# GroupNorm plus eight-head attention block over 16 images: split-float32r matmuls, a five-engine software pipeline with hand-written semaphores, weight and residual rings

A Trainium2 kernel in raw Bass, reviewed for correctness before it was run.

## The reference

~~~python
import numpy as np
import jax
import jax.numpy as jnp
def _softmax(x, axis=-1):
    return jax.nn.softmax(x, axis=axis)
def _gelu(x):
    return jax.nn.gelu(x, approximate=True)
def _silu(x):
    return jax.nn.silu(x)
def _sigmoid(x):
    return jax.nn.sigmoid(x)
def _layernorm(x, axis=-1, eps=1e-5):
    m = jnp.mean(x, axis=axis, keepdims=True)
    v = jnp.var(x, axis=axis, keepdims=True)
    return (x - m) / jnp.sqrt(v + eps)
def _scatter_add(tgt, idx, src, axis=0):
    return tgt.at[idx].add(src)
def _segment_sum(src, seg, n):
    return jax.ops.segment_sum(src, seg, n)
kernel_name = 'mk_conv_seq_d1_conv_nchw512_b19259'
def setup_inputs(seed: int = 0):
    np.random.seed(seed)
    _w = jnp.asarray
    def _rec_inputs():
        import jax
        import jax.numpy as jnp
        _gk = jax.random.key(seed)
        x = 7.22e-05 + 1 * jax.random.normal(jax.random.fold_in(_gk, 1), (16, 512, 32, 32), jnp.float32)
        return x
    x = _rec_inputs()
    def _L0_conv_setup():
        import jax, jax.numpy as jnp
        import numpy as np
        C = 512
        NUM_HEADS = 8
        HEAD_DIM = C // NUM_HEADS
        GROUPS = 32
        EPS = 1e-05
        def _group_norm(x, w, b):
            N, Cc, H, W = x.shape
            xg = x.reshape(N, GROUPS, Cc // GROUPS, H, W)
            mean = xg.mean(axis=(2, 3, 4), keepdims=True)
            var = xg.var(axis=(2, 3, 4), keepdims=True)
            xg = (xg - mean) * jax.lax.rsqrt(var + EPS)
            return xg.reshape(N, Cc, H, W) * w[None, :, None, None] + b[None, :, None, None]
        key = jax.random.key(seed)
        ks = jax.random.split(key, 7)
        N, H, W = (16, 32, 32)
        x = jax.random.normal(ks[0], (N, C, H, W), dtype=jnp.float32)
        norm_w = jax.random.normal(ks[1], (C,), dtype=jnp.float32) * 0.02 + 1.0
        norm_b = jax.random.normal(ks[2], (C,), dtype=jnp.float32) * 0.02
        qkv_w = jax.random.normal(ks[3], (3 * C, C), dtype=jnp.float32) * (1.0 / np.sqrt(C))
        qkv_b = jax.random.normal(ks[4], (3 * C,), dtype=jnp.float32) * 0.02
        proj_w = jax.random.normal(ks[5], (C, C), dtype=jnp.float32) * (1.0 / np.sqrt(C))
        proj_b = jax.random.normal(ks[6], (C,), dtype=jnp.float32) * 0.02
        return {'x': x, 'norm_w': norm_w, 'norm_b': norm_b, 'qkv_w': qkv_w, 'qkv_b': qkv_b, 'proj_w': proj_w, 'proj_b': proj_b}
    _L0_conv_all = _L0_conv_setup()
    _L0_conv_in = {k: v for k, v in _L0_conv_all.items() if k in ('norm_w', 'norm_b', 'qkv_w', 'qkv_b', 'proj_w', 'proj_b', )}
    del _L0_conv_all
    return {
        "x": x,
        "L0_conv_norm_w": _L0_conv_in["norm_w"],
        "L0_conv_norm_b": _L0_conv_in["norm_b"],
        "L0_conv_qkv_w": _L0_conv_in["qkv_w"],
        "L0_conv_qkv_b": _L0_conv_in["qkv_b"],
        "L0_conv_proj_w": _L0_conv_in["proj_w"],
        "L0_conv_proj_b": _L0_conv_in["proj_b"],
    }
def reference(x, L0_conv_norm_w, L0_conv_norm_b, L0_conv_qkv_w, L0_conv_qkv_b, L0_conv_proj_w, L0_conv_proj_b):
    import jax
    import jax.numpy as jnp
    def _L0_conv_ref(x, norm_w, norm_b, qkv_w, qkv_b, proj_w, proj_b):
        import jax, jax.numpy as jnp
        import numpy as np
        C = 512
        NUM_HEADS = 8
        HEAD_DIM = C // NUM_HEADS
        GROUPS = 32
        EPS = 1e-05
        def _group_norm(x, w, b):
            N, Cc, H, W = x.shape
            xg = x.reshape(N, GROUPS, Cc // GROUPS, H, W)
            mean = xg.mean(axis=(2, 3, 4), keepdims=True)
            var = xg.var(axis=(2, 3, 4), keepdims=True)
            xg = (xg - mean) * jax.lax.rsqrt(var + EPS)
            return xg.reshape(N, Cc, H, W) * w[None, :, None, None] + b[None, :, None, None]
        N, Cc, H, W = x.shape
        S = H * W
        h = _group_norm(x, norm_w, norm_b)
        qkv = jnp.einsum('nchw,oc->nohw', h, qkv_w) + qkv_b[None, :, None, None]
        q, k, v = jnp.split(qkv, 3, axis=1)
        q = q.reshape(N, NUM_HEADS, HEAD_DIM, S)
        k = k.reshape(N, NUM_HEADS, HEAD_DIM, S)
        v = v.reshape(N, NUM_HEADS, HEAD_DIM, S)
        scale = HEAD_DIM ** (-0.5)
        attn = jnp.einsum('nhds,nhdt->nhst', q, k) * scale
        attn = jax.nn.softmax(attn, axis=-1)
        out = jnp.einsum('nhst,nhdt->nhds', attn, v)
        out = out.reshape(N, Cc, H, W)
        out = jnp.einsum('nchw,oc->nohw', out, proj_w) + proj_b[None, :, None, None]
        return out + x
    def _gn(v, G=32, eps=1e-5):
        B_, C_, H_, W_ = v.shape
        g = v.reshape(B_, G, C_ // G, H_, W_)
        m = jnp.mean(g, axis=(2, 3, 4), keepdims=True)
        s = jnp.var(g, axis=(2, 3, 4), keepdims=True)
        return ((g - m) / jnp.sqrt(s + eps)).reshape(v.shape)
    def _ln_c(v, eps=1e-6):
        m = jnp.mean(v, axis=1, keepdims=True)
        s = jnp.var(v, axis=1, keepdims=True)
        return (v - m) / jnp.sqrt(s + eps)
    def _ln_t(v, eps=1e-5):
        m = jnp.mean(v, axis=-1, keepdims=True)
        s = jnp.var(v, axis=-1, keepdims=True)
        return (v - m) / jnp.sqrt(s + eps)
    def _to_tokens(v):
        B_, C_, H_, W_ = v.shape
        return v.reshape(B_, C_, H_ * W_).transpose(0, 2, 1)
    def _from_tokens(t, like):
        B_, C_, H_, W_ = like.shape
        return t.transpose(0, 2, 1).reshape(B_, C_, H_, W_)
    x = _L0_conv_ref(x, L0_conv_norm_w, L0_conv_norm_b, L0_conv_qkv_w, L0_conv_qkv_b, L0_conv_proj_w, L0_conv_proj_b)
    return x
_drawn_inputs = setup_inputs
def setup_inputs(seed=0):
    import zlib
    import numpy as np
    out = dict(_drawn_inputs(seed))
    spreads = {}
    factors = {'L0_conv_norm_w': 8.0,
     'L0_conv_qkv_b': 2.894,
     'L0_conv_proj_b': 21.776,
     'L0_conv_norm_b': 2.891}
    for name, (base, spread) in spreads.items():
        noise = np.random.default_rng([zlib.crc32(name.encode()), seed]).standard_normal(out[name].shape)
        drawn = base * np.exp(spread * noise) if base else spread * noise
        out[name] = jnp.asarray(drawn.astype(out[name].dtype))
    for name, factor in factors.items():
        out[name] = (out[name] * factor).astype(out[name].dtype)
    return out
~~~

## The kernel

A first version; none has passed the check yet.

The kernel runs group norm, QKV projection, softmax attention, output projection and the residual add for 16 images in one raw program. Each operand of the QKV, score, PV and projection matmuls is split into high and low float32r parts so that float32r passes reach near-fp32 accuracy. Work is cut into 16 tile slots per head pair: the next pair's QKV chunks, the previous image's projection and the next image's norm fill the gaps between score, transpose and PV steps. Weights are pre-split into DRAM scratch and streamed through a four-slot ring, while SP prefetches residual tiles two slots ahead and stores results one slot behind.

~~~python
from contextlib import ExitStack
import concourse.bass as bass
from concourse import mybir
N_IMG, C, S = 16, 512, 1024
HEADS, D = 8, 64
P128 = 128
KT = C // P128
PAIRS = HEADS // 2
ST = S // P128
TILES = 2 * ST
GRP = 8
GW = 256
HALF = 512
EPS = 1e-5
SCALE = D ** -0.5
CHUNKS = 6
PROJ = 2 * KT
WRING = 4
LAST = N_IMG - 1
QKV_SLOTS = [[1, 2, 3, 4, 5, 6], [1, 3, 5, 7, 9, 11], [1, 2, 3, 4, 5, 6], [2, 4, 6, 8, 10, 12]]
VT_SLOT = [11, 13, 8, 14]
PROJ_SLOTS = [7, 8, 9, 10, 12, 13, 14, 15]
STAT_SLOTS = [0, 2, 4, 6]
GN_MEAN_SLOT, GN_VAR_SLOT = 8, 10
NORM_SLOTS = [7, 9, 11, 13]
def qkv_chunk_at(p, slot, has_next):
    if p == PAIRS - 1 and not has_next:
        return None
    return QKV_SLOTS[p].index(slot) if slot in QKV_SLOTS[p] else None
def proj_chunk_at(p, slot, has_prev):
    return PROJ_SLOTS.index(slot) if p == 0 and has_prev and slot in PROJ_SLOTS else None
def vt_at(p, slot, has_next):
    return slot == VT_SLOT[p] and (p < PAIRS - 1 or has_next)
def block_list(has_prev, has_next):
    out = []
    for p in range(PAIRS):
        if p < PAIRS - 1 or has_next:
            out += [("qkv", p + 1, t) for t in range(3)]
        if p == 0 and has_prev:
            out += [("proj", m) for m in range(KT)]
    return out
def block_use(n, local):
    if isinstance(n, int) and n == 0:
        u = 3 + local
        return u % WRING, u // WRING + 1
    return (local - 1) % WRING, n * 4 + ((local - 1) // WRING + 1)
def build(nc, x, wqkvT, bqkv, wpT, bp, gnw, gnb, ident_in, avg_in, out):
    fp32, f32r = mybir.dt.float32, mybir.dt.float32r
    ACT = mybir.ActivationFunctionType
    ALU = mybir.AluOpType
    AX = mybir.AxisListType.X
    w_scr = nc.dram_tensor("w_scr", [3 * PAIRS + KT, P128, 2 * KT * P128], fp32, kind="Internal").ap()
    r_scr = nc.dram_tensor("r_scr", [2, 2, S], fp32, kind="Internal").ap()
    with ExitStack() as ctx:
        def sb(name, shape, dt=fp32):
            return ctx.enter_context(nc.sbuf_tensor(name, shape, dt))
        def sem(name):
            return ctx.enter_context(nc.semaphore(name))
        h_hi = sb("h_hi", [P128, KT, S], f32r)
        h_lo = sb("h_lo", [P128, KT, S], f32r)
        w_ring = sb("w_ring", [P128, WRING, 2, KT, P128], f32r)
        Q = sb("Q", [P128, 2, 2, S], f32r)
        K = sb("K", [P128, 2, 2, 2, S], f32r)
        V = sb("V", [P128, 2, ST, 2, 2 * D], f32r)
        pt_hi = sb("pt_hi", [P128, 2, ST, GW], f32r)
        pt_lo = sb("pt_lo", [P128, 2, ST, GW], f32r)
        prob = sb("prob", [P128, 2, S])
        a_hi = sb("a_hi", [P128, KT, S], f32r)
        a_lo = sb("a_lo", [P128, KT, S], f32r)
        x_t = sb("x_t", [P128, 2, S])
        U = sb("U", [P128, 2, S])
        R = sb("R", [P128, S])
        v32 = sb("v32", [P128, S])
        o_tmp = sb("o_tmp", [P128, GW])
        res = sb("res", [P128, 3, HALF])
        ident = sb("ident", [P128, P128])
        avg = sb("avg", [P128, P128])
        b_qkv = sb("b_qkv", [P128, 3 * PAIRS])
        b_p = sb("b_p", [P128, KT])
        gn_w = sb("gn_w", [P128, KT])
        gn_b = sb("gn_b", [P128, KT])
        nmax = sb("nmax", [P128, 2])
        rsum = sb("rsum", [P128, 2, TILES])
        rcp = sb("rcp", [P128, TILES])
        rT = sb("rT", [TILES, P128])
        bn6 = sb("bn6", [P128, 2, 6])
        mv = sb("mv", [P128, KT, 2])
        gmean = sb("gmean", [P128, KT])
        gdev = sb("gdev", [P128, KT])
        gvar = sb("gvar", [P128, KT])
        grs = sb("grs", [P128, KT])
        m_half = sb("m_half", [P128, KT])
        gn_a = sb("gn_a", [P128, KT])
        gn_c = sb("gn_c", [P128, KT])
        ps_s = ctx.enter_context(nc.psum_tensor("ps_s", [P128, 2, S], fp32))
        ps_t = ctx.enter_context(nc.psum_tensor("ps_t", [P128, S], fp32))
        ps_o = ctx.enter_context(nc.psum_tensor("ps_o", [P128, HALF], fp32))
        ps_f = ctx.enter_context(nc.psum_tensor("ps_f", [P128, HALF], fp32))
        scores_done = sem("scores_done")
        ptrans_done = sem("ptrans_done")
        pv_done = sem("pv_done")
        qkv_done = sem("qkv_done")
        vtrans_done = sem("vtrans_done")
        proj_done = sem("proj_done")
        rtrans_done = sem("rtrans_done")
        gavg_done = sem("gavg_done")
        exp_done = sem("exp_done")
        pt_hi_done = sem("pt_hi_done")
        qkv_hi_done = sem("qkv_hi_done")
        v_hi_done = sem("v_hi_done")
        o_copy_done = sem("o_copy_done")
        a_hi_done = sem("a_hi_done")
        h_hi_done = sem("h_hi_done")
        w_hi_done = sem("w_hi_done")
        max_done = sem("max_done")
        pt_lo_done = sem("pt_lo_done")
        qk_lo_done = sem("qk_lo_done")
        v_lo_done = sem("v_lo_done")
        o_add_done = sem("o_add_done")
        rcp_done = sem("rcp_done")
        rcopy_done = sem("rcopy_done")
        stat_done = sem("stat_done")
        gn_done = sem("gn_done")
        h32_done = sem("h32_done")
        res_done = sem("res_done")
        w_lo_done = sem("w_lo_done")
        bias_done = sem("bias_done")
        dve_step = sem("dve_step")
        root_done = sem("root_done")
        mul_done = sem("mul_done")
        a_lo_done = sem("a_lo_done")
        h_lo_done = sem("h_lo_done")
        half_set = sem("half_set")
        const_in = sem("const_in")
        w_raw_in = [sem(f"w_raw_in{i}") for i in range(4)]
        w_stored = [sem(f"w_stored{i}") for i in range(WRING)]
        w_in = [sem(f"w_in{i}") for i in range(WRING)]
        k_copied = sem("k_copied")
        x_in = [sem(f"x_in{i}") for i in range(2)]
        r_out = sem("r_out")
        r_in = sem("r_in")
        res_in = [sem(f"res_in{i}") for i in range(3)]
        res_out = [sem(f"res_out{i}") for i in range(3)]
        block = ctx.enter_context(nc.Block())
        def over_images(eng, body):
            body(0, False, True)
            with eng.Fori(1, LAST) as n:
                body(n, True, True)
            body(LAST, True, False)
        def w_block(kind):
            return 3 * (kind[1] % PAIRS) + kind[2] if kind[0] == "qkv" else 3 * PAIRS + kind[1]
        def block_freed(eng, n, kind):
            if kind[0] == "qkv":
                eng.wait_ge(qkv_done, (n * PAIRS + kind[1]) * CHUNKS + 2 * (kind[2] + 1))
            else:
                eng.wait_ge(proj_done, (n - 1) * PROJ + 2 * (kind[1] + 1))
        @block.sync
        def _(sp):
            sp.dma_start(ident[:], ident_in).then_inc(const_in, 16)
            sp.dma_start(avg[:], avg_in).then_inc(const_in, 16)
            sp.dma_start(b_qkv[:], bqkv).then_inc(const_in, 16)
            sp.dma_start(b_p[:], bp).then_inc(const_in, 16)
            sp.dma_start(gn_w[:], gnw).then_inc(const_in, 16)
            sp.dma_start(gn_b[:], gnb).then_inc(const_in, 16)
            def load_x(m, use):
                k, s = use % KT, use % 2
                if use in (0, 1):
                    if not (isinstance(m, int) and m == 0):
                        sp.wait_ge(h_lo_done, KT * m - 1 + use)
                elif use < 6:
                    sp.wait_ge(stat_done, KT * m + use - 1)
                else:
                    sp.wait_ge(h_lo_done, KT * m + use - 5)
                sp.dma_start(x_t[:, s, :], x[m, k * P128:(k + 1) * P128, :]).then_inc(x_in[s], 16)
            def load_w_raw(b):
                p, t = b // 3, b % 3
                if b < 3 * PAIRS:
                    src = wqkvT[:, t * C + p * P128:t * C + (p + 1) * P128]
                else:
                    m = b - 3 * PAIRS
                    src = wpT[:, m * P128:(m + 1) * P128]
                if b >= 4:
                    sp.wait_ge(w_lo_done, b - 3)
                dst = prob[:, (b % 4) // 2, (b % 2) * HALF:(b % 2 + 1) * HALF]
                sp.dma_start(dst.rearrange("p (k o) -> p k o", k=KT),
                             src.rearrange("(k p) o -> p k o", p=P128)).then_inc(w_raw_in[b % 4], 16)
            def store_w(b):
                sp.wait_ge(w_hi_done, b + 1)
                sp.wait_ge(w_lo_done, b + 1)
                sp.dma_start(w_scr[b], w_ring[:, b % WRING].rearrange("p a k o -> p (a k o)").bitcast(fp32)).then_inc(w_stored[b % WRING], 16)
            def load_w(b, slot):
                sp.dma_start(w_ring[:, slot].rearrange("p a k o -> p (a k o)").bitcast(fp32), w_scr[b]).then_inc(w_in[slot], 16)
            def copy_k(P, par, half):
                sp.wait_ge(qk_lo_done, P * 4 + 3 + half)
                cols = slice(half * HALF, (half + 1) * HALF)
                sp.dma_start(K[D:P128, par, 0, :, cols].bitcast(fp32), K[0:D, par, 0, :, cols].bitcast(fp32)).then_inc(k_copied, 16)
                sp.dma_start(K[0:D, par, 1, :, cols].bitcast(fp32), K[D:P128, par, 1, :, cols].bitcast(fp32)).then_inc(k_copied, 16)
            def spread_r(P, par):
                sp.wait_ge(rcopy_done, P + 1)
                sp.dma_start(r_scr[par].rearrange("h (t s) -> (h t) s", s=P128), rT[:]).then_inc(r_out, 16)
                sp.wait_ge(r_out, (P + 1) * 16)
                if not (isinstance(P, int) and P == 0):
                    sp.wait_ge(mul_done, P)
                sp.dma_start(R[0:D, :], r_scr[par, 0:1, :].broadcast_to((D, S))).then_inc(r_in, 16)
                sp.dma_start(R[D:P128, :], r_scr[par, 1:2, :].broadcast_to((D, S))).then_inc(r_in, 16)
            def res_use(m, c):
                return c % 2, m * (PROJ // 2) + c // 2 + 1
            def load_res(m, c):
                s, uses = res_use(m, c)
                if not (isinstance(m, int) and m == 0 and c < 2):
                    sp.wait_ge(res_out[s], (uses - 1) * 16)
                mt, half = c // 2, c % 2
                sp.dma_start(res[:, s, :], x[m, mt * P128:(mt + 1) * P128, half * HALF:(half + 1) * HALF]
                             ).then_inc(res_in[s], 16)
            def store_res(m, c):
                s, _ = res_use(m, c)
                mt, half = c // 2, c % 2
                sp.wait_ge(res_done, m * PROJ + c + 1)
                sp.dma_start(out[m, mt * P128:(mt + 1) * P128, half * HALF:(half + 1) * HALF], res[:, s, :]
                             ).then_inc(res_out[s], 16)
            for b in range(4):
                load_w_raw(b)
            load_x(0, 0)
            load_x(0, 1)
            for b in range(3 * PAIRS + KT):
                store_w(b)
                if b + 4 < 3 * PAIRS + KT:
                    load_w_raw(b + 4)
                if b < 4:
                    load_x(0, b + 2)
            load_x(0, 6)
            load_x(0, 7)
            for s in range(WRING):
                sp.wait_ge(w_stored[s], 16 * (3 * PAIRS + KT) // WRING)
            for b in range(3):
                load_w(b, b)
            copy_k(0, 0, 0)
            copy_k(0, 0, 1)
            def body(n, has_prev, has_next):
                blocks = block_list(has_prev, has_next)
                before = [("qkv", 0, 0), ("qkv", 0, 1), ("qkv", 0, 2)]
                if not (isinstance(n, int) and n == 0):
                    before = [("qkv", -1, 2)] + before
                issued = [0]
                def load_blocks(upto):
                    while issued[0] < min(upto, len(blocks)):
                        local = issued[0]
                        slot, _ = block_use(n, local)
                        prior = (before + blocks)[local + len(before) - WRING] if local + len(before) >= WRING else None
                        if prior is not None:
                            block_freed(sp, n, prior)
                        load_w(w_block(blocks[local]), slot)
                        issued[0] += 1
                for p in range(PAIRS):
                    P = n * PAIRS + p
                    used = 0
                    for i in range(TILES):
                        if p == 0 and i == 0:
                            load_blocks(4 if has_prev else 4)
                        if i == 2 and (p > 0 or has_prev):
                            spread_r(P - 1, (p - 1) % 2)
                        c = qkv_chunk_at(p, i - 1, has_next)
                        if c is not None and c % 2 == 1:
                            load_blocks(issued[0] + 1)
                        c = qkv_chunk_at(p, i - 2, has_next)
                        if c in (2, 3):
                            copy_k(P + 1, (p + 1) % 2, c - 2)
                        c = proj_chunk_at(p, i + 2, has_prev)
                        if c is not None:
                            load_res(n - 1, c)
                        c = proj_chunk_at(p, i - 1, has_prev)
                        if c is not None and c % 2 == 1:
                            load_blocks(issued[0] + 1)
                        c = proj_chunk_at(p, i - 1, has_prev)
                        if c is not None:
                            store_res(n - 1, c)
                        if p == 1 and i == 0 and has_prev:
                            store_res(n - 1, PROJ - 1)
                            load_blocks(issued[0] + 1)
                        if has_next and p == 1 and i + 1 in STAT_SLOTS:
                            load_x(n + 1, STAT_SLOTS.index(i + 1))
                        if has_next and p == 0 and i == TILES - 1:
                            load_x(n + 1, 0)
                        if has_next and p == 2 and i == 0:
                            load_x(n + 1, 4)
                            load_x(n + 1, 5)
                        if has_next and p == 2 and i - 3 in NORM_SLOTS[0:2]:
                            load_x(n + 1, 6 + NORM_SLOTS.index(i - 3))
                load_blocks(len(blocks))
            over_images(sp, body)
            for m in range(KT):
                u = 16 * N_IMG - 4 + m
                if m == 0:
                    block_freed(sp, LAST, ("proj", KT - 1))
                else:
                    block_freed(sp, LAST, ("qkv", 3, m - 1))
                load_w(3 * PAIRS + m, u % WRING)
            spread_r(PAIRS * N_IMG - 1, 1)
            for c in range(PROJ):
                load_res(LAST, c)
                if c >= 1:
                    store_res(LAST, c - 1)
            store_res(LAST, PROJ - 1)
            for s in range(2):
                sp.wait_ge(res_out[s], 16 * N_IMG * PROJ // 2)
        @block.tensor
        def _(pe):
            fill_free = [None]
            def take_fill_bank(freed_by):
                if fill_free[0] is not None:
                    pe.wait_ge(*fill_free[0])
                fill_free[0] = freed_by
            def three_passes(w, hi, lo, cols):
                steps = [(k, wh, mov) for k in range(KT) for wh, mov in ((0, hi), (0, lo), (1, hi))]
                for j, (k, wh, mov) in enumerate(steps):
                    last = nc.tensor.matmul(ps_f[:], w_ring[:, w, wh, k, :], mov[:, k, cols],
                                            start=(j == 0), stop=(j == len(steps) - 1))
                return last
            def qkv_chunk(P, c, ring, loads):
                if c % 2 == 0:
                    pe.wait_ge(w_in[ring], loads * 16)
                half = c % 2
                take_fill_bank((qk_lo_done, P * 4 + c + 1) if c < 4 else (qkv_hi_done, P * CHUNKS + c + 1))
                three_passes(ring, h_hi, h_lo, slice(half * HALF, (half + 1) * HALF)).then_inc(qkv_done, 1)
            def h_ready(m):
                pe.wait_ge(h_hi_done, (m + 1) * KT)
                pe.wait_ge(h_lo_done, (m + 1) * KT)
            def proj_chunk(m, c, ring, loads):
                if c == 0:
                    pe.wait_ge(a_hi_done, (m + 1) * PAIRS)
                    pe.wait_ge(a_lo_done, (m + 1) * PAIRS)
                if c % 2 == 0:
                    pe.wait_ge(w_in[ring], loads * 16)
                half = c % 2
                take_fill_bank((res_done, m * PROJ + c + 1))
                three_passes(ring, a_hi, a_lo, slice(half * HALF, (half + 1) * HALF)).then_inc(proj_done, 1)
            def group_average(m, step, src):
                if step == 0:
                    pe.wait_ge(stat_done, (m + 1) * KT)
                else:
                    pe.wait_ge(gn_done, 2 * m + 1)
                take_fill_bank((gn_done, 2 * m + step + 1))
                nc.tensor.matmul(ps_f[:, 0:KT], avg[:], src, start=True, stop=True).then_inc(gavg_done, 1)
            def transpose_v(P, tiles_before):
                pe.wait_ge(qkv_hi_done, (P + 1) * CHUNKS)
                if tiles_before is not None:
                    pe.wait_ge(pt_lo_done, tiles_before)
                for t in range(ST):
                    last = nc.tensor.transpose(ps_t[:, t * P128:(t + 1) * P128], v32[:, t * P128:(t + 1) * P128], ident[:])
                last.then_inc(vtrans_done, 1)
            def transpose_p(P, i, v_before):
                pe.wait_ge(exp_done, P * TILES + i + 1)
                if v_before is not None:
                    pe.wait_ge(v_lo_done, v_before)
                elif i > 0 or not (isinstance(P, int) and P == 0):
                    pe.wait_ge(pt_lo_done, P * TILES + i)
                for t in range(ST):
                    last = nc.tensor.transpose(ps_t[:, t * P128:(t + 1) * P128], prob[:, i % 2, t * P128:(t + 1) * P128], ident[:])
                last.then_inc(ptrans_done, 1)
            def scores(P, par, i):
                if i == 0:
                    pe.wait_ge(qk_lo_done, (P + 1) * 4)
                    pe.wait_ge(k_copied, (P + 1) * 64)
                hd, t = i // ST, i % ST
                for half in range(2):
                    for hl in range(2):
                        last = nc.tensor.matmul(ps_s[:, i % 2, half * HALF:(half + 1) * HALF],
                                                Q[:, par, hd, t * P128:(t + 1) * P128],
                                                K[:, par, hd, hl, half * HALF:(half + 1) * HALF],
                                                start=(hl == 0), stop=(hl == 1))
                last.then_inc(scores_done, 1)
            def pv_group(P, par, g):
                pe.wait_ge(pt_lo_done, P * TILES + 2 * g + 2)
                if g == 0:
                    pe.wait_ge(v_lo_done, P + 1)
                if g > 0 or not (isinstance(P, int) and P == 0):
                    pe.wait_ge(o_add_done, P * GRP + g)
                for t in range(ST):
                    for j, pt in enumerate((pt_hi, pt_lo)):
                        last = nc.tensor.matmul(ps_o[:, 0:GW], V[:, par, t, g // 4, :], pt[:, g % 2, t, :],
                                                start=(t == 0 and j == 0), stop=(t == ST - 1 and j == 1))
                last.then_inc(pv_done, 1)
            def transpose_r(P):
                pe.wait_ge(rcp_done, P + 1)
                take_fill_bank((rcopy_done, P + 1))
                nc.tensor.transpose(ps_f[0:TILES, 0:P128], rcp[:], ident[:]).then_inc(rtrans_done, 1)
            pe.wait_ge(const_in, 96)
            group_average(0, 0, mv[:, :, 0])
            group_average(0, 1, gvar[:])
            h_ready(0)
            for c in range(CHUNKS):
                qkv_chunk(0, c, c // 2, 1)
            transpose_v(0, None)
            scores(0, 0, 0)
            scores(0, 0, 1)
            def body(n, has_prev, has_next):
                fill_free[0] = (qkv_hi_done, (n * PAIRS + 1) * CHUNKS)
                blocks = block_list(has_prev, has_next)
                for p in range(PAIRS):
                    P = n * PAIRS + p
                    for i in range(TILES):
                        first_tile = p == 0 and i == 0
                        v_before = None
                        if first_tile and isinstance(n, int) and n == 0:
                            v_before = 1
                        elif i == 0 and VT_SLOT[p - 1] == TILES - 1:
                            v_before = P + 1
                        elif i > 0 and vt_at(p, i - 1, has_next):
                            v_before = P + 2
                        transpose_p(P, i, v_before)
                        if i + 2 < TILES:
                            scores(P, p % 2, i + 2)
                        elif p < PAIRS - 1 or has_next:
                            scores(P + 1, (p + 1) % 2, i + 2 - TILES)
                        if i == 0 and (p > 0 or has_prev):
                            transpose_r(P - 1)
                            pv_group(P - 1, (p - 1) % 2, GRP - 1)
                        if i > 0 and i % 2 == 0:
                            pv_group(P, p % 2, i // 2 - 1)
                        c = qkv_chunk_at(p, i, has_next)
                        if c is not None:
                            if p == PAIRS - 1 and c == 0:
                                h_ready(n + 1)
                            ring, loads = block_use(n, blocks.index(("qkv", p + 1, c // 2)))
                            qkv_chunk(P + 1, c, ring, loads)
                        c = proj_chunk_at(p, i, has_prev)
                        if c is not None:
                            ring, loads = block_use(n, blocks.index(("proj", c // 2)))
                            proj_chunk(n - 1, c, ring, loads)
                        if p == 1 and has_next:
                            if i == GN_MEAN_SLOT:
                                group_average(n + 1, 0, mv[:, :, 0])
                            if i == GN_VAR_SLOT:
                                group_average(n + 1, 1, gvar[:])
                        if vt_at(p, i, has_next):
                            transpose_v(P + 1, P * TILES + i + 1)
            over_images(pe, body)
            last_pair = PAIRS * N_IMG - 1
            transpose_r(last_pair)
            pv_group(last_pair, (PAIRS - 1) % 2, GRP - 1)
            for c in range(PROJ):
                u = 16 * N_IMG - 4 + c // 2
                proj_chunk(LAST, c, u % WRING, u // WRING + 1)
        @block.scalar
        def _(act):
            def exp_tile(P, par, i):
                act.wait_ge(max_done, P * TILES + i + 1)
                if i == 0 and not (isinstance(P, int) and P < 2):
                    act.wait_ge(rcp_done, P - 1)
                nc.scalar.activation(prob[:, i % 2, :], ps_s[:, i % 2, :], ACT.Exp, bias=nmax[:, i % 2:i % 2 + 1],
                                     accum_out=rsum[:, par, i:i + 1]).then_inc(exp_done, 1)
            def pt_hi_tile(P, i):
                act.wait_ge(ptrans_done, P * TILES + i + 1)
                g = i // 2
                if i % 2 == 0 and (g >= 2 or not (isinstance(P, int) and P == 0)):
                    act.wait_ge(pv_done, P * GRP + g - 1)
                nc.scalar.copy(pt_hi[:, g % 2, :, (i % 2) * P128:(i % 2 + 1) * P128],
                               ps_t[:].rearrange("p (t s) -> p t s", s=P128)).then_inc(pt_hi_done, 1)
            def qkv_hi(P, par, p, c):
                t, half = c // 2, c % 2
                cols = slice(half * HALF, (half + 1) * HALF)
                act.wait_ge(qkv_done, P * CHUNKS + c + 1)
                b = 3 * p + t
                if t == 2:
                    nc.scalar.activation(v32[:, cols], ps_f[:], ACT.Identity, bias=b_qkv[:, b:b + 1]).then_inc(qkv_hi_done, 1)
                    return
                A = Q[0:D, par, 0, cols] if t == 0 else K[0:D, par, 0, 0, cols]
                B = Q[D:P128, par, 1, cols] if t == 0 else K[D:P128, par, 1, 0, cols]
                nc.scalar.activation(A, ps_f[0:D, :], ACT.Identity, bias=b_qkv[0:D, b:b + 1])
                nc.scalar.activation(B, ps_f[D:P128, :], ACT.Identity, bias=b_qkv[D:P128, b:b + 1]).then_inc(qkv_hi_done, 1)
            def v_hi(P, par):
                act.wait_ge(vtrans_done, P + 1)
                dst = V[:, par].rearrange("p t h c -> p (t h) c")[:, :, 0:D]
                nc.scalar.copy(dst, ps_t[:].rearrange("p (a c) -> p a c", c=D)).then_inc(v_hi_done, 1)
            def o_copy(P, g):
                act.wait_ge(pv_done, P * GRP + g + 1)
                if g // 4 == 0:
                    nc.scalar.copy(o_tmp[0:D, :], ps_o[D:P128, 0:GW]).then_inc(o_copy_done, 1)
                else:
                    nc.scalar.copy(o_tmp[D:P128, :], ps_o[0:D, 0:GW]).then_inc(o_copy_done, 1)
            def a_hi_pair(P, par, p):
                act.wait_ge(mul_done, P + 1)
                if p == 0 and not (isinstance(P, int) and P == 0):
                    act.wait_ge(proj_done, P * 2)
                nc.scalar.copy(a_hi[:, p, :], U[:, par, :]).then_inc(a_hi_done, 1)
            def h_hi_tile(m, k):
                act.wait_ge(h32_done, m * KT + k + 1)
                if k == 0 and not (isinstance(m, int) and m == 0):
                    act.wait_ge(qkv_done, m * PAIRS * CHUNKS)
                nc.scalar.copy(h_hi[:, k, :], x_t[:, k % 2, :]).then_inc(h_hi_done, 1)
            act.wait_ge(const_in, 96)
            for b in range(3 * PAIRS + KT):
                act.wait_ge(w_raw_in[b % 4], 16 * (b // 4 + 1))
                if b >= WRING:
                    act.wait_ge(w_stored[b % WRING], 16 * (b // WRING))
                src = prob[:, (b % 4) // 2, (b % 2) * HALF:(b % 2 + 1) * HALF]
                is_q = b < 3 * PAIRS and b % 3 == 0
                nc.scalar.mul(w_ring[:, b % WRING, 0].rearrange("p k o -> p (k o)"), src,
                              SCALE if is_q else 1.0).then_inc(w_hi_done, 1)
            for k in range(KT):
                h_hi_tile(0, k)
            act.wait_ge(bias_done, 1)
            for c in range(CHUNKS):
                qkv_hi(0, 0, 0, c)
            v_hi(0, 0)
            exp_tile(0, 0, 0)
            def body(n, has_prev, has_next):
                for p in range(PAIRS):
                    P = n * PAIRS + p
                    for i in range(TILES):
                        pt_hi_tile(P, i)
                        if i + 1 < TILES:
                            exp_tile(P, p % 2, i + 1)
                        elif p < PAIRS - 1 or has_next:
                            exp_tile(P + 1, (p + 1) % 2, 0)
                        if vt_at(p, i, has_next):
                            v_hi(P + 1, (p + 1) % 2)
                        if i == 1 and (p > 0 or has_prev):
                            o_copy(P - 1, GRP - 1)
                        if i >= 3 and i % 2 == 1:
                            o_copy(P, (i - 3) // 2)
                        c = qkv_chunk_at(p, i - 1, has_next)
                        if c is not None:
                            qkv_hi(P + 1, (p + 1) % 2, (p + 1) % PAIRS, c)
                        if i == 5 and (p > 0 or has_prev):
                            a_hi_pair(P - 1, (p - 1) % 2, (p - 1) % PAIRS)
                        if p == 2 and has_next and i in NORM_SLOTS:
                            h_hi_tile(n + 1, NORM_SLOTS.index(i))
            over_images(act, body)
            last_pair = PAIRS * N_IMG - 1
            o_copy(last_pair, GRP - 1)
            a_hi_pair(last_pair, 1, PAIRS - 1)
        @block.vector
        def _(dve):
            def as32(ap):
                return ap.bitcast(fp32)
            def max_tile(P, i):
                dve.wait_ge(scores_done, P * TILES + i + 1)
                nc.vector.tensor_reduce(nmax[:, i % 2:i % 2 + 1], ps_s[:, i % 2, :], AX, ALU.max,
                                        negate=True).then_inc(max_done, 1)
            def pt_lo_tile(P, i):
                dve.wait_ge(pt_hi_done, P * TILES + i + 1)
                g = i // 2
                cols = slice((i % 2) * P128, (i % 2 + 1) * P128)
                nc.vector.tensor_tensor(pt_lo[:, g % 2, :, cols], ps_t[:].rearrange("p (t s) -> p t s", s=P128),
                                        as32(pt_hi[:, g % 2, :, cols]), ALU.subtract).then_inc(pt_lo_done, 1)
            def qk_lo(P, par, p, c):
                t, half = c // 2, c % 2
                cols = slice(half * HALF, (half + 1) * HALF)
                b = 3 * p + t
                dve.wait_ge(qkv_hi_done, P * CHUNKS + c + 1)
                low, up = slice(0, D), slice(D, P128)
                for hd, own, other in ((0, low, up), (1, up, low)):
                    if t == 0:
                        dst, hi = Q[other, par, hd, cols], Q[own, par, hd, cols]
                    else:
                        dst, hi = K[own, par, hd, 1, cols], K[own, par, hd, 0, cols]
                    last = nc.vector.scalar_tensor_tensor(out=dst, in0=ps_f[own, :], scalar=b_qkv[own, b:b + 1],
                                                          in1=as32(hi), op0=ALU.add, op1=ALU.subtract)
                last.then_inc(qk_lo_done, 1)
            def v_lo(P, par):
                dve.wait_ge(v_hi_done, P + 1)
                both = V[:, par].rearrange("p t h c -> p (t h) c")
                nc.vector.tensor_tensor(both[:, :, D:2 * D], ps_t[:].rearrange("p (a c) -> p a c", c=D),
                                        as32(both[:, :, 0:D]), ALU.subtract).then_inc(v_lo_done, 1)
            def o_add(P, par, g):
                dve.wait_ge(o_copy_done, P * GRP + g + 1)
                if g == 0 and not (isinstance(P, int) and P < 2):
                    dve.wait_ge(a_lo_done, P - 1)
                own = slice(0, D) if g // 4 == 0 else slice(D, P128)
                nc.vector.tensor_tensor(U[own, par, (g % 4) * GW:(g % 4 + 1) * GW], ps_o[own, 0:GW], o_tmp[own, :],
                                        ALU.add).then_inc(o_add_done, 1)
            def recip(P, par):
                dve.wait_ge(exp_done, (P + 1) * TILES)
                if not (isinstance(P, int) and P == 0):
                    dve.wait_ge(rtrans_done, P)
                nc.vector.reciprocal(rcp[:], rsum[:, par, :]).then_inc(rcp_done, 1)
            def r_copy(P):
                dve.wait_ge(rtrans_done, P + 1)
                if not (isinstance(P, int) and P == 0):
                    dve.wait_ge(r_out, P * 16)
                nc.vector.tensor_copy(rT[:], ps_f[0:TILES, 0:P128]).then_inc(rcopy_done, 1)
            steps = [0]
            def link(ins, m, per=24):
                steps[0] += 1
                ins.then_inc(dve_step, 1)
                dve.wait_ge(dve_step, m * per + steps[0])
            GN_LINKS = KT + 3 + 7
            def stats_tile(m, k):
                if k == 0:
                    steps[0] = 0
                dve.wait_ge(x_in[k % 2], 16 * (m * KT + k // 2 + 1))
                if k == 0 and not (isinstance(m, int) and m == 0):
                    dve.wait_ge(gavg_done, 2 * m)
                for half in range(2):
                    ins = nc.vector.bn_stats(bn6[:, half, :], x_t[:, k % 2, half * HALF:(half + 1) * HALF])
                link(ins, m, GN_LINKS)
                nc.vector.bn_aggr(mv[:, k, :], bn6[:]).then_inc(stat_done, 1)
                dve.wait_ge(stat_done, m * KT + k + 1)
            def deviations(m):
                dve.wait_ge(gavg_done, 2 * m + 1)
                link(nc.vector.tensor_copy(gmean[:], ps_f[:, 0:KT]), m, GN_LINKS)
                link(nc.vector.tensor_tensor(gdev[:], mv[:, :, 0], gmean[:], ALU.subtract), m, GN_LINKS)
                link(nc.vector.tensor_tensor(gdev[:], gdev[:], gdev[:], ALU.mult), m, GN_LINKS)
                nc.vector.tensor_tensor(gvar[:], mv[:, :, 1], gdev[:], ALU.add).then_inc(gn_done, 1)
            def group_variance(m):
                dve.wait_ge(gavg_done, 2 * m + 2)
                nc.vector.tensor_scalar(gvar[:], ps_f[:, 0:KT], EPS, None, ALU.add).then_inc(gn_done, 1)
            def coefficients(m):
                dve.wait_ge(root_done, m + 1)
                link(nc.vector.tensor_tensor(gvar[:], gvar[:], grs[:], ALU.mult), m, GN_LINKS)
                link(nc.vector.tensor_tensor(gvar[:], gvar[:], grs[:], ALU.mult), m, GN_LINKS)
                link(nc.vector.tensor_scalar(gvar[:], gvar[:], -0.5, 1.5, ALU.mult, ALU.add), m, GN_LINKS)
                link(nc.vector.tensor_tensor(gvar[:], grs[:], gvar[:], ALU.mult), m, GN_LINKS)
                link(nc.vector.tensor_tensor(gn_a[:], gvar[:], gn_w[:], ALU.mult), m, GN_LINKS)
                link(nc.vector.tensor_tensor(gdev[:], gmean[:], gn_a[:], ALU.mult), m, GN_LINKS)
                link(nc.vector.tensor_tensor(gn_c[:], gn_b[:], gdev[:], ALU.subtract), m, GN_LINKS)
            def h32_tile(m, k):
                dve.wait_ge(x_in[k % 2], 16 * (m * KT + 2 + k // 2 + 1))
                nc.vector.tensor_scalar(x_t[:, k % 2, :], x_t[:, k % 2, :], gn_a[:, k:k + 1], gn_c[:, k:k + 1],
                                        ALU.mult, ALU.add).then_inc(h32_done, 1)
            def proj_out(m, c):
                dve.wait_ge(proj_done, m * PROJ + c + 1)
                dve.wait_ge(res_in[c % 2], 16 * (m * (PROJ // 2) + c // 2 + 1))
                nc.vector.scalar_tensor_tensor(out=res[:, c % 2, :], in0=ps_f[:], scalar=b_p[:, c // 2:c // 2 + 1],
                                               in1=res[:, c % 2, :], op0=ALU.add, op1=ALU.add).then_inc(res_done, 1)
            dve.wait_ge(const_in, 96)
            for p in range(PAIRS):
                last = nc.vector.tensor_scalar(b_qkv[:, 3 * p:3 * p + 1], b_qkv[:, 3 * p:3 * p + 1], SCALE, None, ALU.mult)
            last.then_inc(bias_done, 1)
            def w_lo(b):
                dve.wait_ge(w_hi_done, b + 1)
                src = prob[:, (b % 4) // 2, (b % 2) * HALF:(b % 2 + 1) * HALF]
                hi = w_ring[:, b % WRING, 0].rearrange("p k o -> p (k o)")
                lo = w_ring[:, b % WRING, 1].rearrange("p k o -> p (k o)")
                is_q = b < 3 * PAIRS and b % 3 == 0
                nc.vector.scalar_tensor_tensor(out=lo, in0=src, scalar=SCALE if is_q else 1.0, in1=as32(hi),
                                               op0=ALU.mult, op1=ALU.subtract).then_inc(w_lo_done, 1)
            for b in range(3 * PAIRS + KT):
                w_lo(b)
                if b % 2 == 1 and b // 2 < KT:
                    stats_tile(0, b // 2)
                if b == 10:
                    deviations(0)
                    group_variance(0)
                    coefficients(0)
            for k in range(KT):
                h32_tile(0, k)
            dve.wait_ge(bias_done, 1)
            for c in range(4):
                qk_lo(0, 0, 0, c)
            v_lo(0, 0)
            max_tile(0, 0)
            def body(n, has_prev, has_next):
                for p in range(PAIRS):
                    P = n * PAIRS + p
                    for i in range(TILES):
                        if i == 0 and (p > 0 or has_prev):
                            recip(P - 1, (p - 1) % 2)
                        if i + 1 < TILES:
                            max_tile(P, i + 1)
                        elif p < PAIRS - 1 or has_next:
                            max_tile(P + 1, 0)
                        pt_lo_tile(P, i)
                        if vt_at(p, i, has_next):
                            v_lo(P + 1, (p + 1) % 2)
                        if p == 1 and i == 0 and has_prev:
                            proj_out(n - 1, PROJ - 1)
                        if i == 0 and (p > 0 or has_prev):
                            r_copy(P - 1)
                        if i == 1 and (p > 0 or has_prev):
                            o_add(P - 1, (p - 1) % 2, GRP - 1)
                        if i >= 3 and i % 2 == 1:
                            o_add(P, p % 2, (i - 3) // 2)
                        c = qkv_chunk_at(p, i - 1, has_next)
                        if c is not None and c < 4:
                            qk_lo(P + 1, (p + 1) % 2, (p + 1) % PAIRS, c)
                        c = proj_chunk_at(p, i - 1, has_prev)
                        if c is not None:
                            proj_out(n - 1, c)
                        if p == 1 and has_next:
                            if i in STAT_SLOTS:
                                stats_tile(n + 1, STAT_SLOTS.index(i))
                            if i == GN_MEAN_SLOT + 1:
                                deviations(n + 1)
                            if i == GN_VAR_SLOT + 1:
                                group_variance(n + 1)
                            if i == GN_VAR_SLOT + 2:
                                coefficients(n + 1)
                        if p == 2 and has_next and i + 1 in NORM_SLOTS:
                            h32_tile(n + 1, NORM_SLOTS.index(i + 1))
            over_images(dve, body)
            last_pair = PAIRS * N_IMG - 1
            recip(last_pair, 1)
            r_copy(last_pair)
            o_add(last_pair, 1, GRP - 1)
            for c in range(PROJ):
                proj_out(LAST, c)
        @block.gpsimd
        def _(pool):
            def h_lo_tile(m, k):
                pool.wait_ge(h_hi_done, m * KT + k + 1)
                nc.gpsimd.tensor_tensor(h_lo[:, k, :], x_t[:, k % 2, :], h_hi[:, k, :].bitcast(fp32),
                                        ALU.subtract).then_inc(h_lo_done, 1)
            def normalise_pair(P, par, p):
                pool.wait_ge(r_in, (P + 1) * 32)
                pool.wait_ge(o_add_done, (P + 1) * GRP)
                nc.gpsimd.tensor_tensor(U[:, par, :], U[:, par, :], R[:], ALU.mult).then_inc(mul_done, 1)
                pool.wait_ge(a_hi_done, P + 1)
                nc.gpsimd.tensor_tensor(a_lo[:, p, :], U[:, par, :], a_hi[:, p, :].bitcast(fp32),
                                        ALU.subtract).then_inc(a_lo_done, 1)
            def root(m):
                pool.wait_ge(gn_done, 2 * m + 2)
                nc.gpsimd.tensor_tensor(grs[:], gvar[:], m_half[:], ALU.pow).then_inc(root_done, 1)
            nc.gpsimd.memset(m_half[:], -0.5).then_inc(half_set, 1)
            pool.wait_ge(half_set, 1)
            root(0)
            for k in range(KT):
                h_lo_tile(0, k)
            def body(n, has_prev, has_next):
                for p in range(PAIRS):
                    P = n * PAIRS + p
                    if p > 0 or has_prev:
                        normalise_pair(P - 1, (p - 1) % 2, (p - 1) % PAIRS)
                    if p == 1 and has_next:
                        root(n + 1)
                    if p == 2 and has_next:
                        for k in range(KT):
                            h_lo_tile(n + 1, k)
            over_images(pool, body)
            normalise_pair(PAIRS * N_IMG - 1, 1, PAIRS - 1)
def kernel(x, L0_conv_norm_w, L0_conv_norm_b, L0_conv_qkv_w, L0_conv_qkv_b, L0_conv_proj_w, L0_conv_proj_b):
    import numpy as np
    import concourse.bacc as bacc
    from concourse.bass_utils import run_bass_kernel_spmd
    x, nw, nb, qw, qb, pw, pb = (np.asarray(a) for a in (
        x, L0_conv_norm_w, L0_conv_norm_b, L0_conv_qkv_w, L0_conv_qkv_b, L0_conv_proj_w, L0_conv_proj_b))
    group = C // 32
    arrays = {
        "x": np.ascontiguousarray(x.reshape(N_IMG, C, S)),
        "wqkvT": np.ascontiguousarray(qw.T),
        "bqkv": np.ascontiguousarray(qb.reshape(3, PAIRS, P128).transpose(2, 1, 0).reshape(P128, 3 * PAIRS)),
        "wpT": np.ascontiguousarray(pw.T),
        "bp": np.ascontiguousarray(pb.reshape(KT, P128).T),
        "gnw": np.ascontiguousarray(nw.reshape(KT, P128).T),
        "gnb": np.ascontiguousarray(nb.reshape(KT, P128).T),
        "ident_in": np.eye(P128, dtype=np.float32),
        "avg_in": np.kron(np.eye(P128 // group, dtype=np.float32), np.full((group, group), 1.0 / group, np.float32)),
    }
    nc = bacc.Bacc("TRN2", target_bir_lowering=False, num_devices=1, dynamic_dma_scratch_size=1024)
    aps = [nc.dram_tensor(n, a.shape, mybir.dt.from_np(a.dtype), kind="ExternalInput").ap() for n, a in arrays.items()]
    out = nc.dram_tensor("out", (N_IMG, C, S), mybir.dt.float32, kind="ExternalOutput").ap()
    build(nc, *aps, out)
    r = run_bass_kernel_spmd(nc, [arrays], core_ids=[0])
    return r.results[0]["out"].reshape(N_IMG, C, 32, 32)
~~~

## The check

The check is the build for the chip, then a run in the instruction-level simulator with its race detector on. The run must end, and the outputs must be finite and agree with the reference within bounds. The ways it can end:

A. it passes
B. a data race: two accesses to the same memory (SBUF, PSUM or DRAM) that nothing orders, a PSUM bank conflict among them
C. a semaphore race: a wait that different increments can meet, or an increment or clear that is not ordered with a wait and can change what the wait sees
D. deadlock or hang: instructions wait on each other for ever, whether the build finds the cycle, the simulator stops, or the run times out
E. NaN or inf turns up in an output or on the way
F. wrong values: finite, but they differ from the reference by more than the check allows
G. a read of memory that was never written or still holds another tile's data, or an access out of bounds
H. the build refuses the kernel: no space, an operand or instruction that the hardware rules do not allow, or a check of the builder such as low-precision accumulation
I. the chip stops the program with an error

## The review, before the run

**Space.** The SBUF tensors add up to about 222,200 bytes per partition. That fits 224 KiB less the 1024 bytes of scratch requested. PSUM is 4 + 2 + 1 + 1 = 8 banks. About 59 semaphores are used.

**Prologue.** `load_w_raw`, `w_hi`, `w_lo` and `store_w` chain through `w_raw_in`, `w_lo_done` and `w_stored`. The final wait is 64 per slot for four stores. The x loads need `stat_done` 1 to 4 in step with `stats_tile` after `w_lo` 1, 3, 5 and 7. No cycle.

**PSUM banks.**
- `ps_f`: `take_fill_bank` makes PE wait for the last reader.
- `ps_s`: PE passes `exp_done` in `transpose_p` before `scores(i+2)`.
- `ps_t`: guarded by `pt_lo_done` or `v_lo_done`.
- `ps_o`: guarded by `o_add_done`.
- ACT reads before DVE in `ps_t`, `ps_o` and `ps_f`, and DVE before ACT in `ps_s`, with a semaphore between them.

**Weight ring.** For n ≥ 1 the use number is 16n − 1 + local, which `block_use` reproduces. `before` supplies the block four uses back. In the tail, m = 0 waits on `("proj", KT - 1)` although the slot's previous block is `("qkv", 2, 2)`. SP has already passed `copy_k` for pair 3, which implies that block is finished, so this is safe.

**Other reuse.**
- K copies: 64 per pair, waited in full.
- R and `r_scr`: ordered by `mul_done`.
- U: `a_lo_done`. `a_hi`: `proj_done >= 2P`.
- `dve_step`: 4 + 3 + 7 = 14 links per image, which matches `GN_LINKS`.
- Q, K and V halves are all written before they are read.

**Residual ring, the least trusted place.** `res` has three slots and there are three `res_in`/`res_out` semaphores, but `res_use` returns `c % 2`, so only two are used. For c ≥ 2, `load_res(m, c)` runs `sp.wait_ge(res_out[s], (uses - 1) * 16)`, so the store of chunk c − 2 must have landed. SP alone issues that store, in program order.

The issue slots follow from `PROJ_SLOTS = [7, 8, 9, 10, 12, 13, 14, 15]`. Loads are selected with `i + 2` and stores with `i - 1`:

| chunk | load at i | store at i |
|---|---|---|
| 0 | 5 | 8 |
| 1 | 6 | 9 |
| 2 | 7 | 10 |
| 3 | 8 | 11 |

Take the first Fori trip, n = 1, m = 0, p = 0. At i = 5 and 6 the thresholds are 0, so SP passes. At i = 7 `load_res(0, 2)` has s = 0 and uses = 2, so it waits for `res_out[0] >= 16`. The only instruction that can raise `res_out[0]` is `store_res(0, 0)`, which SP reaches at i = 8. The semaphore is still 0, because image 0's body has no projection. SP therefore waits on its own later instruction.

The rest follows. DVE computes chunks 0 and 1, then stops in `proj_out` for chunk 2 at `res_in[0] >= 32`. PE stops at chunk 3 because `take_fill_bank` needs `res_done` 3. ACT and Pool then starve. Nothing else increments either semaphore.

The tail loop calls `store_res(LAST, c - 1)` right after each load, so `load_res(c + 1)` finds its store already issued. Only `body`, when it has a previous image, has the inversion. A third slot alone would not cure it: `load_res(3)` at i = 8 still precedes `store_res(0)` within that same slot.

**Could something fail earlier?** Build risks are the float32r operands filled by DMA through `.bitcast(fp32)` and `ALU.pow` on gpsimd. The bitcast fits the Trainium skill's "DMA: Bandwidth & Descriptors", which says a float32r destination counts as a cast and casts belong to the gpsimd queue. No unordered access was found in image 0. The numerics look right: the q scale goes into both weight and bias, and a Newton step refines the power.

A 1%, B 4%, C 2%, D 80%, E 1%, F 2%, G 1%, H 8%, I 1%.

Forecast: D.

## The result

The version deadlocked.

~~~text
DeadlockException: Deadlock detected!
simulate(): machine quiescent with 31 timeline(s) still parked — deadlock:
  core 0 I-10591: parked on SemWait { wait: SyncWait { sync_type: semaphore, id: 152, ant_name: Some("r_in"), wait_mode: sem_ge_reg, wait_value: None, wait_reg: Some("Pool_tmp_10587") }, receive_overhead_ns: 8 }
  core 0 I-10695: parked on SemWait { wait: SyncWait { sync_type: semaphore, id: 156, ant_name: Some("res_out0"), wait_mode: sem_ge_reg, wait_value: None, wait_reg: Some("SP_tmp_326") }, receive_overhead_ns: 0 }
  core 0 I-3128: parked on DeviceAcquire { device: Engine { engine: PE, component: WAIT_STAGE }, role: OTHER, parts: DeviceParts { mask: 65535, mode: 0 } }
  core 0 I-3128: parked on SemWait { wait: SyncWait { sync_type: semaphore, id: 126, ant_name: Some("res_done"), wait_mode: sem_ge_reg, wait_value: None, wait_reg: Some("PE_tmp_3125") }, receive_overhead_ns: 29 }
  core 0 I-3129: parked on DeviceAcquire { device: Engine { engine: PE, component: WAIT_STAGE }, role: OTHER, parts: DeviceParts { mask: 65535, mode: 0 } }
  core 0 I-3130: parked on DeviceAcquire { device: Engine { engine: PE, component: WAIT_STAGE }, role: OTHER, parts: DeviceParts { mask: 65535, mode: 0 } }
  core 0 I-3131: parked on DeviceAcquire { device: Engine { engine: PE, component: WAIT_STAGE }, role: OTHER, parts: DeviceParts { mask: 65535, mode: 0 } }
  core 0 I-3132: parked on DeviceAcquire { device: Engine { engine: PE, component: WAIT_STAGE }, role: OTHER, parts: DeviceParts { mask: 65535, mode: 0 } }
  core 0 I-3133: parked on DeviceAcquire { device: Engine { engine: PE, component: WAIT_STAGE }, role: OTHER, parts: DeviceParts { mask: 65535, mode: 0 } }
  core 0 I-3134: parked on DeviceAcquire { device: Engine { engine: PE, component: WAIT_STAGE }, role: OTHER, parts: DeviceParts { mask: 65535, mode: 0 } }
  core 0 I-3135: parked on DeviceAcquire { device: Engine { engine: PE, component: WAIT_STAGE }, role: OTHER, parts: DeviceParts { mask: 65535, mode: 0 } }
  core 0 I-7629: parked on SemWait { wait: SyncWait { sync_type: semaphore, id: 101, ant_name: Some("ptrans_done"), wait_mode: sem_ge_reg, wait_value: None, wait_reg: Some("Activation_tmp_7624") }, receive_overhead_ns: 8 }
~~~

## The repair

A later version passed the same check. Against the failing version:

~~~diff
--- before.py
+++ after.py
@@ -15,6 +15,7 @@
 SCALE = D ** -0.5
 CHUNKS = 6
 PROJ = 2 * KT
+RES = 4
 WRING = 4
 LAST = N_IMG - 1
 QKV_SLOTS = [[1, 2, 3, 4, 5, 6], [1, 3, 5, 7, 9, 11], [1, 2, 3, 4, 5, 6], [2, 4, 6, 8, 10, 12]]
@@ -72,7 +73,7 @@
         R = sb("R", [P128, S])
         v32 = sb("v32", [P128, S])
         o_tmp = sb("o_tmp", [P128, GW])
-        res = sb("res", [P128, 3, HALF])
+        res = sb("res", [P128, RES, HALF])
         ident = sb("ident", [P128, P128])
         avg = sb("avg", [P128, P128])
         b_qkv = sb("b_qkv", [P128, 3 * PAIRS])
@@ -139,8 +140,8 @@
         x_in = [sem(f"x_in{i}") for i in range(2)]
         r_out = sem("r_out")
         r_in = sem("r_in")
-        res_in = [sem(f"res_in{i}") for i in range(3)]
-        res_out = [sem(f"res_out{i}") for i in range(3)]
+        res_in = [sem(f"res_in{i}") for i in range(RES)]
+        res_out = [sem(f"res_out{i}") for i in range(RES)]
         block = ctx.enter_context(nc.Block())
         def over_images(eng, body):
             body(0, False, True)
@@ -204,10 +205,10 @@
                 sp.dma_start(R[0:D, :], r_scr[par, 0:1, :].broadcast_to((D, S))).then_inc(r_in, 16)
                 sp.dma_start(R[D:P128, :], r_scr[par, 1:2, :].broadcast_to((D, S))).then_inc(r_in, 16)
             def res_use(m, c):
-                return c % 2, m * (PROJ // 2) + c // 2 + 1
+                return c % RES, m * (PROJ // RES) + c // RES + 1
             def load_res(m, c):
                 s, uses = res_use(m, c)
-                if not (isinstance(m, int) and m == 0 and c < 2):
+                if not (isinstance(m, int) and m == 0 and c < RES):
                     sp.wait_ge(res_out[s], (uses - 1) * 16)
                 mt, half = c // 2, c % 2
                 sp.dma_start(res[:, s, :], x[m, mt * P128:(mt + 1) * P128, half * HALF:(half + 1) * HALF]
@@ -301,8 +302,8 @@
                 if c >= 1:
                     store_res(LAST, c - 1)
             store_res(LAST, PROJ - 1)
-            for s in range(2):
-                sp.wait_ge(res_out[s], 16 * N_IMG * PROJ // 2)
+            for s in range(RES):
+                sp.wait_ge(res_out[s], 16 * N_IMG * PROJ // RES)
         @block.tensor
         def _(pe):
             fill_free = [None]
@@ -621,9 +622,9 @@
                                         ALU.mult, ALU.add).then_inc(h32_done, 1)
             def proj_out(m, c):
                 dve.wait_ge(proj_done, m * PROJ + c + 1)
-                dve.wait_ge(res_in[c % 2], 16 * (m * (PROJ // 2) + c // 2 + 1))
-                nc.vector.scalar_tensor_tensor(out=res[:, c % 2, :], in0=ps_f[:], scalar=b_p[:, c // 2:c // 2 + 1],
-                                               in1=res[:, c % 2, :], op0=ALU.add, op1=ALU.add).then_inc(res_done, 1)
+                dve.wait_ge(res_in[c % RES], 16 * (m * (PROJ // RES) + c // RES + 1))
+                nc.vector.scalar_tensor_tensor(out=res[:, c % RES, :], in0=ps_f[:], scalar=b_p[:, c // 2:c // 2 + 1],
+                                               in1=res[:, c % RES, :], op0=ALU.add, op1=ALU.add).then_inc(res_done, 1)
             dve.wait_ge(const_in, 96)
             for p in range(PAIRS):
                 last = nc.vector.tensor_scalar(b_qkv[:, 3 * p:3 * p + 1], b_qkv[:, 3 * p:3 * p + 1], SCALE, None, ALU.mult)
~~~

## Which parts matter

Each of these was run through the same check:

- only the part of the repair at lines 18 to 18 (from `WRING = 4`) of the failing version: deadlocked, as before
- the repair without its part at lines 75 to 75 (from `res = sb("res", [P128, 3, HALF])`) of the failing version: was refused by the build ("IndexError: index 3 for dimension 1 is out of range [0, 3) for [128, 3, 512]. Note bass does not support negative indexing. /   line 291, in _: over_images(sp, body) /   line 149, in over_images: body(n, True, True)")
- the repair without its part at lines 142 to 143 (from `res_in = [sem(f"res_in{i}") for i in range(3)]`) of the failing version: was refused by the build ("IndexError: list index out of range /   line 291, in _: over_images(sp, body) /   line 149, in over_images: body(n, True, True)")
- the repair without its part at lines 207 to 210 (from `return c % 2, m * (PROJ // 2) + c // 2 + 1`) of the failing version: deadlocked, as before
- the repair without its part at lines 304 to 305 (from `for s in range(2):`) of the failing version: deadlocked, as before
- the repair without its part at lines 624 to 626 (from `dve.wait_ge(res_in[c % 2], 16 * (m * (PROJ // 2) + c // 2 + 1))`) of the failing version: deadlocked, as before

## Why

**The fault** lies in SP's residual ring. `res_use` returns `c % 2`, so chunk c reuses the slot of chunk c − 2. For c ≥ 2, `load_res` runs `sp.wait_ge(res_out[s], (uses - 1) * 16)`, which means the store of chunk c − 2 must have landed. SP also issues that store.

SP's order comes from the loop over i. A load is selected by `proj_chunk_at(p, i + 2, has_prev)` and a store by `proj_chunk_at(p, i - 1, has_prev)`. Within one i the load stands before the store. With `PROJ_SLOTS = [7, 8, 9, 10, 12, 13, 14, 15]`:

- loads 0 to 7 fall at i = 5, 6, 7, 8, 10, 11, 12, 13;
- stores 0 to 6 fall at i = 8, 9, 10, 11, 13, 14, 15, and store 7 at p = 1, i = 0.

So `load_res` of chunk 2 (i = 7) stands in code before `store_res` of chunk 0 (i = 8). The load waits for the store, and SP cannot pass the load to issue it.

**Order of events, counted from the code.** Image 0 has no projection, so the first trip is n = 1, m = 0.

1. Loads 0 and 1 have threshold 0 and pass.
2. Load 2 has uses = 2 and needs `res_out[0] >= 16`, while the semaphore is 0. This is the line naming `res_out0` with an SP register.
3. DVE finishes chunks 0 and 1. It stops at slot 10 in `proj_out` of chunk 2, which needs `res_in[0] >= 32`.
4. PE reaches chunk 3 in slot 10, where `take_fill_bank` needs `res_done >= 3`. This is the `res_done` line.
5. ACT goes on to `pt_hi_tile` of slot 11, which needs a transpose that PE has not issued. This is the `ptrans_done` line.
6. Pool finishes the previous image's last pair and then waits for `r_in` of this image's first pair. `spread_r` for that pair stands at p = 1, i = 2, beyond SP's stop. This is the `r_in` line.

**The repair** makes the ring four deep, and that is a real cure. Load c now waits for store c − 4: loads 4 to 7 at i = 10 to 13 follow stores 0 to 3 at i = 8 to 11. Loads 0 to 3 of the next image follow stores 4 to 7 of the trip before. No wait was dropped.

All its parts belong together, as the runs show:

- The constant `RES = 4` alone deadlocked as before, since nothing uses it.
- Without the buffer or the semaphore lists, the build was refused on an index.
- Without the `res_use` part, SP keeps the same inverted wait.
- Without the final-wait part it deadlocked. By count each slot receives 32 stores, or 512, against a wait for 1024.
- Without the `proj_out` part it deadlocked. By count, load 4 satisfies chunk 2's wait on `res_in[0] >= 32`, but chunk 4 needs 48. SP meanwhile waits in store 4 for that chunk.

Three slots would still invert, not run: load 3 and store 0 share i = 8 with the load first, and load 7 and store 4 share i = 13.

**Not settled.** The message counts 31 parked timelines, and only twelve lines are printed. DVE's wait is not among them and comes from the code. The tool does not name the trip; a register wait fits the loop body, where n is not a Python constant. Keeping two slots and moving the loads behind the stores was not run.

## On a chip

The fault would hang a chip too: SP waits for a semaphore that only its own later instruction raises, and no timing changes that. This rests on the code and on the Trainium skill's "Debugging Trainium Hangs", which lists unsatisfiable semaphore waits as a cause of hangs; no chip run is shown.

## The review in hindsight

The forecast and the cause were both right. The deciding step was to turn the slot predicates into SP's issue order. The table of load and store slots put load 2 at i = 7 and store 0 at i = 8, and the review then asked who else could raise `res_out[0]`: "SP therefore waits on its own later instruction."

The predicted chain agrees with the tool's lines: SP on `res_out0` and PE on `res_done`, with ACT and Pool starved behind them. Counting on to the next waits would also have named ACT's `ptrans_done` and Pool's `r_in`.

The remark that a third slot alone would not help follows from the code order within i = 8. It agrees with a repair that went to four slots, although three slots were not run. The build doubts over the float32r `.bitcast(fp32)` DMAs and `ALU.pow` on gpsimd are closed by the later version, which keeps both and passed.

## What to carry to other kernels

When one in-order engine both prefetches into a ring and issues the stores that free it, write its loads and stores in issue order, including the order inside one iteration. The load of use c must stand after the store of use c minus the depth, and here it also waits for that store to land, so the depth depends on the prefetch lead, the store lag and the order inside one iteration: here lead 2 plus lag 1 gives 3, yet by count three slots would still invert. When the depth changes, change the buffer, the semaphores, the slot formula, the consumer's wait and the final count together; here each of these left out failed the same check.
